# A change to a kernel

A Trainium2 kernel in Tile for eight cores. Each change is traced through the code before it is run; then its result is given, and at the end why.

## The inputs

From the reference program:

~~~python
kernel_name = 'mk_seq_preln_d1_jaxref_r4_57722a'
~~~

The reference program's inputs, by name, type and shape, before any split over the cores:

~~~text
L0_attn_y_all: bfloat16 [2, 2048, 256]
L0_attn_Wq: bfloat16 [256, 256]
L0_attn_bq: bfloat16 [256]
L0_attn_Wk: bfloat16 [256, 256]
L0_attn_bk: bfloat16 [256]
L0_attn_Wv: bfloat16 [256, 256]
L0_attn_bv: bfloat16 [256]
L0_attn_Wo: bfloat16 [256, 256]
L0_attn_bo: bfloat16 [256]
L0_ffn_W_r: bfloat16 [256, 256]
L0_ffn_W_k: bfloat16 [256, 256]
L0_ffn_W_v: bfloat16 [256, 256]
L0_ffn_mu_r: bfloat16 [256]
L0_ffn_mu_k: bfloat16 [256]
~~~

## The kernel

This version passes the check below.

~~~python
import contextlib
import concourse.bass as bass
import concourse.tile as tile
from concourse import mybir
from concourse.libnrt import PhysicalAddress, get_dma_mask_from_physical, logical_to_physical_core_id
from concourse.masks import make_identity
F32 = mybir.dt.float32
BF16 = mybir.dt.bfloat16
ALU = mybir.AluOpType
ACTF = mybir.ActivationFunctionType
AX = mybir.AxisListType
POOL = mybir.EngineType.Pool
T = 2048
D = 256
EPS = 1e-5
NEG = -1e30
SHIFT = 20.0
GROUP = [list(range(8))]
def input_shard_spec():
    return {"L0_attn_y_all": ("core_a", None, None)}
def rank_phys(arm, r):
    lg = arm.logical - arm.logical % 8 + r
    phys = logical_to_physical_core_id(lg % 128, arm.node_id_4, trn_type="TRN2")
    return PhysicalAddress.from_phys(phys), get_dma_mask_from_physical(arm.pa.phys, phys)
def kernel(tc, ins, outs):
    nc = tc.nc
    x = ins["L0_attn_y_all"]
    out = outs[0]
    pid = nc.partition_id()
    c = pid % 4
    b4 = (pid // 4) * 4
    with contextlib.ExitStack() as ctx:
        const = ctx.enter_context(tc.sbuf_pool(name="const", bufs=1))
        work = ctx.enter_context(tc.sbuf_pool(name="work", bufs=4))
        psS = ctx.enter_context(tc.psum_pool(name="psS", bufs=3))
        psA = ctx.enter_context(tc.psum_pool(name="psA", bufs=3))
        psC = ctx.enter_context(tc.psum_pool(name="psC", bufs=2))
        def wtile(n, shape=(128, 2, D), dt=BF16):
            return const.tile(list(shape), dt, name=n)
        halo = [wtile(f"halo{s}", (128, 2, 8, 2)) for s in range(4)]
        fin = [wtile(f"fin{s}", (128, 8, D)) for s in range(4)]
        cc = ctx.enter_context(
            tc.collective(replica_groups=GROUP, shared_outs=[t[:, 1] for t in halo] + [t[:] for t in fin], sems=8)
        )
        ET = mybir.EngineType
        ctx.enter_context(tc.manual_schedule(engines={ET.PE, ET.Activation, ET.DVE, ET.Pool, ET.SP}))
        x_sb = wtile("x_sb", (128, 4, 4, D))
        xv = x[0].rearrange("(s u p) d -> p s u d", p=128, u=4)
        w = {}
        def load_x(t, eng, s=slice(0, 4)):
            eng.dma_start(out=x_sb[:, s, t, :], in_=xv[:, s, bass.ds((c + t) % 4, 1), :].rearrange("p s u d -> p s (u d)"))
        def load_w(n, eng):
            w[n] = wtile(n)
            eng.dma_start(out=w[n][:], in_=ins["L0_" + n][:, :].rearrange("(h p) d -> p h d", p=128))
        vecs = wtile("vecs", (1, 5, D))
        def load_vec(i, n, eng):
            eng.dma_start(out=vecs[:, i, :], in_=ins["L0_" + n][:].rearrange("(o d) -> o d", o=1))
        load_w("attn_Wq", nc.scalar)
        load_w("attn_Wk", nc.scalar)
        load_vec(0, "attn_bq", nc.scalar)
        load_x(0, nc.sync, slice(0, 2))
        load_x(0, nc.sync, slice(2, 4))
        for t in range(1, 4):
            load_x(t, nc.sync)
        for n in ["attn_Wv", "attn_Wo", "ffn_W_r", "ffn_W_k", "ffn_W_v"]:
            load_w(n, nc.sync)
        nc.scalar.preload_act_table_set("exp_and_others")
        ones = wtile("ones", (128, 512))
        nc.vector.memset(ones[:], 1.0)
        ident = wtile("ident", (128, 128))
        make_identity(nc, ident[:])
        tri = wtile("tri", (128, 128))
        nc.gpsimd.memset(tri[:], 0.0)
        nc.gpsimd.affine_select(out=tri[:], in_=tri[:], compare_op=ALU.is_ge, fill=NEG,
                                base=0, pattern=[[1, 128]], channel_multiplier=-1)
        for i, n in enumerate(["attn_bv", "attn_bo", "ffn_mu_r", "ffn_mu_k"]):
            load_vec(1 + i, n, nc.gpsimd)
        sht = wtile("sht", (128, 1), F32)
        nc.vector.memset(sht[:], -SHIFT)
        nhalf = wtile("nhalf", (128, 4), F32)
        nc.vector.memset(nhalf[:], -0.5)
        yT = wtile("yT", (128, 2, 4, 129))
        step = wtile("step", (128, 7 * 128))
        nc.vector.memset(step[:, 0:512], NEG)
        nc.vector.memset(step[:, 512:], 0.0)
        far = wtile("far", (128, 4, 128))
        nc.vector.tensor_copy(far[:].rearrange("p t i -> p (t i)"), step[:, bass.ds(c * 128, 512)])
        prev = b4 + (c + 3) % 4
        notfirst = (c + 3) // 4
        nc.vector.memset(halo[0][:, 0], 0.0)
        warm = psC.tile([128, 512], F32, tag="c", name="warm")
        def spin(n):
            for i in range(n):
                nc.tensor.matmul(warm[:], lhsT=ones[:, 0:128], rhs=ones[:], start=True, stop=True)
        cp_act, cp_dve = nc.scalar.copy, nc.vector.tensor_copy
        def transposed(dst, src, eng):
            pt = psA.tile([128, 2, D], BF16, tag="a", name="wt")
            for h in range(2):
                for g in range(2):
                    nc.tensor.transpose(pt[:, g, h * 128:(h + 1) * 128], src[:, h, g * 128:(g + 1) * 128], ident[:])
            eng(dst[:], pt[:])
        xn = wtile("xn", (128, 4, 4, D))
        xnT = wtile("xnT", (128, 2, 4, 4, 128))
        ln = {}
        def stats(g, tiles):
            mv = wtile("mv" + g, (128, len(tiles), 2), F32)
            sts = []
            for s, t in tiles:
                st = work.tile([128, 6], F32, tag="st", name="st", bufs=8)
                nc.vector.bn_stats(st[:], x_sb[:, s, t, :])
                sts.append(st)
            for i, st in enumerate(sts):
                nc.vector.bn_aggr(mv[:, i, :], st[:])
            ln[g] = [tiles, mv]
        def rstd(g):
            tiles, mv = ln[g]
            n = len(tiles)
            rs = wtile("rs" + g, (128, n), F32)
            nc.vector.tensor_scalar(rs[:], mv[:, :, 1], EPS, 1.0, op0=ALU.add, op1=ALU.mult)
            nc.gpsimd.tensor_tensor(rs[:], rs[:], nhalf[:, 0:n], op=ALU.pow)
            ln[g].append(rs)
        def norm(g):
            tiles, mv, rs = ln[g]
            for i, (s, t) in enumerate(tiles):
                nc.vector.tensor_scalar(xn[:, s, t, :], x_sb[:, s, t, :], mv[:, i, 0:1], rs[:, i:i + 1],
                                        op0=ALU.subtract, op1=ALU.mult)
        def turn(g, dst, eng):
            tiles = ln[g][0]
            pt = psA.tile([128, 2, len(tiles), 128], BF16, tag="a", name="xt")
            for i, (s, t) in enumerate(tiles):
                for h in range(2):
                    nc.tensor.transpose(pt[:, h, i, :], xn[:, s, t, h * 128:(h + 1) * 128], ident[:])
            eng(dst, pt[:])
        def keystats(j):
            stats(f"k{j}", [(j, t) for t in (1, 2, 3)])
        def keyturn(j, eng):
            turn(f"k{j}", xnT[:, :, j, 1:4, :], eng)
        wqT, wkT, wvT = wtile("wqT"), wtile("wkT"), wtile("wvT")
        wqk, wvo = wtile("wqk"), wtile("wvo")
        colv, mu1 = wtile("colv", (128, 8), F32), wtile("mu1", (128, 4), F32)
        bqc = wtile("bqc", (128, 2))
        tq = wtile("tq", (128, 2), F32)
        def columns(p, i):
            for h in range(2):
                nc.tensor.matmul(p[:, h:h + 1], lhsT=vecs[:, i, h * 128:(h + 1) * 128], rhs=ones[0:1, 0:1], start=True, stop=True)
        def prep_q():
            p = psA.tile([128, 2, D], F32, tag="a", name="pqk")
            for m in range(2):
                for k in range(2):
                    nc.tensor.matmul(p[:, m, :], lhsT=wqT[:, k, m * 128:(m + 1) * 128], rhs=wkT[:, k, :],
                                     start=(k == 0), stop=(k == 1))
            nc.scalar.activation(wqk[:], p[:], ACTF.Copy, scale=1.0 / 16)
        def prep_tq(pv):
            for m in range(2):
                for k in range(2):
                    nc.tensor.matmul(pv[:, 2 + m:3 + m], lhsT=wkT[:, k, m * 128:(m + 1) * 128], rhs=bqc[:, k:k + 1],
                                     start=(k == 0), stop=(k == 1))
            nc.scalar.activation(tq[:], pv[:, 2:4], ACTF.Copy, scale=1.0 / 16)
        def prep_vo():
            p = psA.tile([128, 2, D], F32, tag="a", name="pvo")
            for m in range(2):
                for k in range(2):
                    nc.tensor.matmul(p[:, m, :], lhsT=wvT[:, k, m * 128:(m + 1) * 128], rhs=w["attn_Wo"][:, k, :],
                                     start=(k == 0), stop=(k == 1))
            nc.scalar.copy(wvo[:], p[:])
        xb = wtile("xb", (128, 4, D), F32)
        bvo = wtile("bvo", (128, D), F32)
        bvr = wtile("bvr", (128, 2, 128))
        def prep_cols():
            pv = psA.tile([128, 8], F32, tag="a", name="pv")
            for i in range(4):
                columns(pv[:, 2 * i:2 * i + 2], i + 1)
            nc.vector.tensor_copy(colv[:], pv[:])
            nc.vector.tensor_scalar(mu1[:], colv[:, 4:8], -1.0, 1.0, op0=ALU.mult, op1=ALU.add)
            for k in range(2):
                nc.gpsimd.tensor_scalar(bvr[:, k, :], ones[:, 0:128], colv[:, k:k + 1], 1.0, op0=ALU.mult, op1=ALU.mult)
        def prep_bias():
            p = psA.tile([128, D], F32, tag="a", name="pbv")
            for k in range(2):
                nc.tensor.matmul(p[:], lhsT=bvr[:, k, :], rhs=w["attn_Wo"][:, k, :], start=(k == 0), stop=False)
            nc.tensor.matmul(p[:], lhsT=ones[0:1, 0:128], rhs=vecs[:, 2, :], start=False, stop=True)
            nc.scalar.copy(bvo[:], p[:])
        def residual(*slots):
            for s in slots:
                nc.gpsimd.tensor_tensor(xb[:, s, :], x_sb[:, s, 0, :], bvo[:], op=ALU.add)
        wr1, wr2, wk1, wk2, wv2 = (wtile(n) for n in ("wr1", "wr2", "wk1", "wk2", "wv2"))
        def prep_mu(n, d1, d2, o):
            pt = psA.tile([128, 2, D], BF16, tag="a", name="wt")
            for h in range(2):
                for g in range(2):
                    nc.tensor.transpose(pt[:, g, h * 128:(h + 1) * 128], w[n][:, h, g * 128:(g + 1) * 128], ident[:])
            for h in range(2):
                nc.scalar.activation(d1[:, h, :], pt[:, h, :], ACTF.Copy, scale=colv[:, 4 + o + h:5 + o + h])
                nc.scalar.activation(d2[:, h, :], pt[:, h, :], ACTF.Copy, scale=mu1[:, o + h:o + h + 1])
        aT = wtile("aT", (128, 2, 512))
        x1 = wtile("x1", (128, 4, D), F32)
        def queries(i):
            cols = slice(256 * i, 256 * i + 256)
            for m in range(2):
                if 2 * i + m < 3:
                    p = psS.tile([128, 256], F32, tag="s", name="pa")
                else:
                    p = psA.tile([128, 256], F32, tag="a", name="pa")
                for h in range(2):
                    nc.tensor.matmul(p[:], lhsT=wqk[:, h, m * 128:(m + 1) * 128], rhs=xnT[:, h, 2 * i:2 * i + 2, 0, :],
                                     start=(h == 0), stop=(h == 1))
                if m:
                    nc.vector.tensor_scalar(aT[:, m, cols], p[:], tq[:, m:m + 1], 0.0, op0=ALU.add, op1=ALU.add)
                else:
                    nc.scalar.activation(aT[:, m, cols], p[:], ACTF.Identity, bias=tq[:, m:m + 1])
        pT = [wtile(f"pT{j}", (128, 4, (4 - j) * 128)) for j in range(4)]
        def scores(j, t0, per):
            n = (4 - j) * 128
            ps = psS.tile([128, per, n], F32, tag="s", name="ps")
            for i in range(per):
                t = t0 + i
                for h in range(2):
                    nc.tensor.matmul(ps[:, i, :], lhsT=xnT[:, h, j, t, :], rhs=aT[:, h, j * 128:512],
                                     start=(i == 0 and h == 0), stop=False)
                if t == 0:
                    nc.tensor.matmul(ps[:, i, 0:128], lhsT=ident[:], rhs=tri[:], start=False, stop=(i == per - 1))
                else:
                    nc.tensor.matmul(ps[:, i, 0:128], lhsT=ident[:], rhs=far[:, t, :], start=False, stop=(i == per - 1))
            nc.scalar.activation(pT[j][:, t0:t0 + per, :], ps[:], ACTF.Exp, bias=sht[:])
        pcs = {}
        def context(s, j0, j1, ts=(0, 1, 2, 3)):
            if s not in pcs:
                pcs[s] = [psC.tile([128, 257], F32, tag="c", name="pc"), 0]
            pc, k = pcs[s]
            for j in range(j0, j1):
                for t in ts:
                    pt = pT[j][:, t, (s - j) * 128:(s - j + 1) * 128]
                    for h in range(2):
                        nc.tensor.matmul(pc[:, h * 128:(h + 1) * 128], lhsT=xn[:, j, t, h * 128:(h + 1) * 128], rhs=pt,
                                         start=(k == 0 and h == 0), stop=False)
                    k += 1
                    nc.tensor.matmul(pc[:, 256:257], lhsT=pt, rhs=ones[:, 0:1], start=False, stop=(k == 4 * s + 4))
            pcs[s][1] = k
        po, ys = {}, {}
        def post_a(s):
            pc = pcs[s][0]
            cT = work.tile([128, 2, 128], BF16, tag="cT", name="cT")
            nc.scalar.copy(cT[:], pc[:, 0:256].rearrange("p (h i) -> p h i", h=2))
            rl = work.tile([128, 1], F32, tag="rl", name="rl")
            nc.scalar.copy(rl[:], pc[:, 256:257])
            nc.vector.reciprocal(rl[:], rl[:])
            po[s] = cT, rl
        def post_b(s):
            cT, rl = po[s]
            p = psA.tile([128, D], F32, tag="a", name="po")
            for h in range(2):
                nc.tensor.matmul(p[:], lhsT=cT[:, h, :], rhs=wvo[:, h, :], start=(h == 0), stop=(h == 1))
            nc.vector.scalar_tensor_tensor(x1[:, s, :], p[:], rl[:], xb[:, s, :], op0=ALU.mult, op1=ALU.add)
            st = work.tile([128, 6], F32, tag="st1", name="st1")
            nc.vector.bn_stats(st[:], x1[:, s, :])
            mv = work.tile([128, 2], F32, tag="mv1", name="mv1")
            nc.vector.bn_aggr(mv[:], st[:])
            rs = work.tile([128, 1], F32, tag="rs1", name="rs1")
            nc.vector.tensor_scalar(rs[:], mv[:, 1:2], EPS, 1.0, op0=ALU.add, op1=ALU.mult)
            nc.gpsimd.tensor_tensor(rs[:], rs[:], nhalf[:, 0:1], op=ALU.pow)
            ys[s] = mv, rs
        def post_y(s):
            mv, rs = ys[s]
            y = work.tile([128, D], BF16, tag="y", name="y")
            nc.vector.tensor_scalar(y[:], x1[:, s, :], mv[:, 0:1], rs[:], op0=ALU.subtract, op1=ALU.mult)
            ys[s] = y
        def post_c(s):
            pt = psA.tile([128, 2, 128], BF16, tag="a", name="yt")
            for h in range(2):
                nc.tensor.transpose(pt[:, h, :], ys[s][:, h * 128:(h + 1) * 128], ident[:])
            send = work.tile([128, 2], BF16, tag="send", name="send")
            nc.scalar.copy(send[:], pt[:, :, 127])
            nc.scalar.copy(yT[:, :, s, 1:129], pt[:])
            incs[s] = cc.remote_dma_broadcast_einops(halo[s][:, 1], send[:], remote_sem=cc.sems[4 + s], repeat="R p h -> S p R h")
        ff, ths, incs = {}, {}, {}
        def halo_wait(s):
            cc.wait_inc(cc.sems[4 + s], incs[s], acquire=[halo[s][:, 1]])
        def halo_in(s):
            nc.vector.tensor_copy(
                yT[:, :, s, 0:1],
                halo[s][:, bass.ds(notfirst, 1), bass.ds(prev, 1), :].rearrange("p a r h -> p h (a r)"))
            if s < 3:
                nc.vector.tensor_copy(halo[s + 1][:, 0], halo[s][:, 1])
        def ff_k(s, part):
            if part == 0:
                ff[s] = psA.tile([128, 2, 128], F32, tag="a", name="pk")
            p, wt = ff[s], (wk1, wk2)[part]
            for f in range(2):
                for h in range(2):
                    nc.tensor.matmul(p[:, f, :], lhsT=wt[:, h, f * 128:(f + 1) * 128], rhs=yT[:, h, s, 1 - part:129 - part],
                                     start=(part == 0 and f == 0 and h == 0), stop=(part == 1 and f == 1 and h == 1))
            if part == 1:
                rk = work.tile([128, 2, 128], BF16, tag="rk", name="rk")
                nc.scalar.activation(rk[:], p[:], ACTF.Relu)
                ff[s] = [rk]
        def ff_sq(s):
            rk, = ff[s]
            ka = work.tile([128, 2, 128], BF16, tag="ka", name="ka")
            nc.vector.tensor_tensor(ka[:], rk[:], rk[:], op=ALU.mult)
            ff[s] = [ka]
        def ff_r(s, part):
            if part == 0:
                ths[s] = psS.tile([128, D], F32, tag="s", name="pr_")
            p, wt = ths[s], (wr1, wr2)[part]
            for h in range(2):
                nc.tensor.matmul(p[:], lhsT=yT[:, h, s, 1 - part:129 - part], rhs=wt[:, h, :],
                                 start=(part == 0 and h == 0), stop=(part == 1 and h == 1))
            if part == 1:
                th = work.tile([128, D], F32, tag="th", name="th")
                nc.scalar.activation(th[:], p[:], ACTF.Tanh, scale=0.5)
                ths[s] = th
        def ff_v(s):
            ka, = ff[s]
            p = psC.tile([128, D], F32, tag="c", name="pv_")
            for f in range(2):
                nc.tensor.matmul(p[:], lhsT=ka[:, f, :], rhs=wv2[:, f, :], start=(f == 0), stop=(f == 1))
            ff[s] = p
        def ff_o(s):
            p, th = ff[s], ths[s]
            o = work.tile([128, D], F32, tag="o", name="o")
            nc.vector.scalar_tensor_tensor(o[:], th[:], 1.0, p[:], op0=ALU.add, op1=ALU.mult)
            ob = work.tile([128, D], BF16, tag="ob", name="ob", bufs=4)
            nc.vector.tensor_tensor(ob[:], o[:], x1[:, s, :], op=ALU.add)
            ff[s] = ob
        def send_out(s):
            ob = ff[s]
            ov = out[:, :, :].rearrange("b (s c p) e -> s p b c e", s=4, c=4)[s]
            nc.sync.dma_start(out=ov[:, 0, 0, :], in_=ob[:], cond=(pid == 0))
            for arm in tc.SwitchCoreId([POOL], n=256):
                r = arm.logical % 8
                if r == 0:
                    cc.wait_entry_barrier(synchronizes=[fin[s][:]])
                    cc.wait_inc(cc.sems[s], 3 * 16 + 4 * 8, acquire=[fin[s][:]])
                else:
                    pa, m = rank_phys(arm, 0)
                    cc.remote_dma(fin[s][:, r, :], ob[:], remote_sem=cc.sems[s], pid=pa.pnc,
                                  routing_id=pa.rid, dma_engine_mask=m)
            nc.sync.dma_start(out=ov[:, 0, 1:4, :], in_=fin[s][:, 1:4, :], cond=(pid == 0))
            nc.sync.dma_start(out=ov[:, 1, :, :], in_=fin[s][:, 4:8, :], cond=(pid == 0))
        spin(4)
        transposed(wqT, w["attn_Wq"], cp_act)
        transposed(wkT, w["attn_Wk"], cp_act)
        pvq = psA.tile([128, 4], F32, tag="a", name="pvq")
        columns(pvq, 0)
        nc.scalar.copy(bqc[:], pvq[:, 0:2])
        spin(2)
        stats("oa", [(0, 0), (1, 0)])
        rstd("oa")
        stats("ob", [(2, 0), (3, 0)])
        rstd("ob")
        prep_q()
        prep_tq(pvq)
        spin(1)
        norm("oa")
        turn("oa", xnT[:, :, 0:2, 0, :], cp_act)
        norm("ob")
        turn("ob", xnT[:, :, 2:4, 0, :], cp_act)
        keystats(0)
        rstd("k0")
        queries(0)
        queries(1)
        scores(0, 0, 1)
        norm("k0")
        scores(1, 0, 1)
        keystats(1)
        rstd("k1")
        scores(2, 0, 1)
        keyturn(0, cp_act)
        prep_cols()
        scores(3, 0, 1)
        transposed(wvT, w["attn_Wv"], cp_act)
        keystats(2)
        rstd("k2")
        scores(0, 1, 1)
        prep_vo()
        scores(0, 2, 1)
        norm("k1")
        prep_bias()
        residual(0)
        scores(0, 3, 1)
        keyturn(1, cp_act)
        keystats(3)
        rstd("k3")
        context(0, 0, 1)
        norm("k2")
        residual(1)
        scores(1, 1, 1)
        post_a(0)
        scores(1, 2, 1)
        keyturn(2, cp_dve)
        post_b(0)
        scores(1, 3, 1)
        context(1, 0, 1)
        norm("k3")
        scores(2, 1, 2)
        post_y(0)
        context(1, 1, 2)
        post_a(1)
        keyturn(3, cp_dve)
        scores(2, 3, 1)
        post_b(1)
        context(2, 0, 1)
        post_c(0)
        halo_wait(0)
        residual(2, 3)
        scores(3, 1, 3)
        context(2, 1, 2)
        post_y(1)
        context(2, 2, 3)
        post_a(2)
        prep_mu("ffn_W_k", wk1, wk2, 2)
        post_c(1)
        halo_wait(1)
        context(3, 0, 1)
        post_b(2)
        prep_mu("ffn_W_r", wr1, wr2, 0)
        context(3, 1, 2)
        halo_in(0)
        transposed(wv2, w["ffn_W_v"], lambda o, i: nc.scalar.activation(o, i, ACTF.Copy, scale=0.5))
        post_y(2)
        context(3, 2, 3)
        post_c(2)
        halo_wait(2)
        context(3, 3, 4)
        post_a(3)
        ff_k(0, 0)
        ff_k(0, 1)
        post_b(3)
        ff_sq(0)
        ff_r(0, 0)
        ff_r(0, 1)
        halo_in(1)
        ff_k(1, 0)
        ff_k(1, 1)
        ff_v(0)
        ff_r(1, 0)
        ff_r(1, 1)
        post_y(3)
        post_c(3)
        halo_in(2)
        ff_o(0)
        send_out(0)
        ff_sq(1)
        ff_v(1)
        ff_k(2, 0)
        ff_k(2, 1)
        ff_o(1)
        send_out(1)
        ff_r(2, 0)
        ff_r(2, 1)
        ff_sq(2)
        ff_k(3, 0)
        ff_r(3, 0)
        ff_v(2)
        ff_o(2)
        send_out(2)
        halo_wait(3)
        halo_in(3)
        ff_k(3, 1)
        ff_r(3, 1)
        ff_sq(3)
        ff_v(3)
        ff_o(3)
        send_out(3)
~~~

## The check

Each version is built for the chip and then run in the instruction-level simulator with its race detector on. The run must end, and the outputs must be finite and agree with the reference within bounds. A version can fail by a data race, a semaphore race, a deadlock, NaN or inf, wrong values, a read of memory that it has not written, or a refusal by the build. The simulator fills memory that was never written with NaN and refuses most reads of bytes that still belong to an earlier tile. Tile gives a tile its slot at its first write; tiles of one tag take their slots in the order in which the code first writes them, while other ready work may be reordered; a deadlock over slots is found when the kernel is built.

## Change 1, to the kernel above

~~~diff
--- before.py
+++ after.py
@@ -28,7 +28,6 @@
     out = outs[0]
     pid = nc.partition_id()
     c = pid % 4
-    b4 = (pid // 4) * 4
     with contextlib.ExitStack() as ctx:
         const = ctx.enter_context(tc.sbuf_pool(name="const", bufs=1))
         work = ctx.enter_context(tc.sbuf_pool(name="work", bufs=4))
@@ -37,10 +36,10 @@
         psC = ctx.enter_context(tc.psum_pool(name="psC", bufs=2))
         def wtile(n, shape=(128, 2, D), dt=BF16):
             return const.tile(list(shape), dt, name=n)
-        halo = [wtile(f"halo{s}", (128, 2, 8, 2)) for s in range(4)]
+        yT = wtile("yT", (128, 2, 4, 129))
         fin = [wtile(f"fin{s}", (128, 8, D)) for s in range(4)]
         cc = ctx.enter_context(
-            tc.collective(replica_groups=GROUP, shared_outs=[t[:, 1] for t in halo] + [t[:] for t in fin], sems=8)
+            tc.collective(replica_groups=GROUP, shared_outs=[yT[:, :, s, 0:1] for s in range(4)] + [t[:] for t in fin], sems=8)
         )
         ET = mybir.EngineType
         ctx.enter_context(tc.manual_schedule(engines={ET.PE, ET.Activation, ET.DVE, ET.Pool, ET.SP}))
@@ -79,15 +78,13 @@
         nc.vector.memset(sht[:], -SHIFT)
         nhalf = wtile("nhalf", (128, 4), F32)
         nc.vector.memset(nhalf[:], -0.5)
-        yT = wtile("yT", (128, 2, 4, 129))
         step = wtile("step", (128, 7 * 128))
         nc.vector.memset(step[:, 0:512], NEG)
         nc.vector.memset(step[:, 512:], 0.0)
         far = wtile("far", (128, 4, 128))
         nc.vector.tensor_copy(far[:].rearrange("p t i -> p (t i)"), step[:, bass.ds(c * 128, 512)])
-        prev = b4 + (c + 3) % 4
-        notfirst = (c + 3) // 4
-        nc.vector.memset(halo[0][:, 0], 0.0)
+        nosend = wtile("nosend", (128, 2))
+        nc.vector.memset(nosend[:], 0.0)
         warm = psC.tile([128, 512], F32, tag="c", name="warm")
         def spin(n):
             for i in range(n):
@@ -268,19 +265,20 @@
             pt = psA.tile([128, 2, 128], BF16, tag="a", name="yt")
             for h in range(2):
                 nc.tensor.transpose(pt[:, h, :], ys[s][:, h * 128:(h + 1) * 128], ident[:])
-            send = work.tile([128, 2], BF16, tag="send", name="send")
+            send = wtile(f"send{s}", (128, 2))
             nc.scalar.copy(send[:], pt[:, :, 127])
             nc.scalar.copy(yT[:, :, s, 1:129], pt[:])
-            incs[s] = cc.remote_dma_broadcast_einops(halo[s][:, 1], send[:], remote_sem=cc.sems[4 + s], repeat="R p h -> S p R h")
-        ff, ths, incs = {}, {}, {}
+            sends[s] = send
+        ff, ths, sends = {}, {}, {-1: nosend}
+        def halo_send(s):
+            for arm in tc.SwitchCoreId([POOL], n=256):
+                r = arm.logical % 8
+                pa, m = rank_phys(arm, r - r % 4 + (r + 1) % 4)
+                assert bin(m).count("1") == 16
+                cc.remote_dma(yT[:, :, s, 0:1], sends[s - r % 4 // 3][:].rearrange("p (h o) -> p h o", o=1),
+                              remote_sem=cc.sems[4 + s], pid=pa.pnc, routing_id=pa.rid, dma_engine_mask=m)
         def halo_wait(s):
-            cc.wait_inc(cc.sems[4 + s], incs[s], acquire=[halo[s][:, 1]])
-        def halo_in(s):
-            nc.vector.tensor_copy(
-                yT[:, :, s, 0:1],
-                halo[s][:, bass.ds(notfirst, 1), bass.ds(prev, 1), :].rearrange("p a r h -> p h (a r)"))
-            if s < 3:
-                nc.vector.tensor_copy(halo[s + 1][:, 0], halo[s][:, 1])
+            cc.wait_inc(cc.sems[4 + s], 16, acquire=[yT[:, :, s, 0:1]])
         def ff_k(s, part):
             if part == 0:
                 ff[s] = psA.tile([128, 2, 128], F32, tag="a", name="pk")
@@ -401,43 +399,43 @@
         post_b(1)
         context(2, 0, 1)
         post_c(0)
+        residual(2, 3)
+        halo_send(0)
         halo_wait(0)
-        residual(2, 3)
         scores(3, 1, 3)
         context(2, 1, 2)
         post_y(1)
         context(2, 2, 3)
         post_a(2)
+        post_c(1)
         prep_mu("ffn_W_k", wk1, wk2, 2)
-        post_c(1)
+        halo_send(1)
         halo_wait(1)
         context(3, 0, 1)
         post_b(2)
+        context(3, 1, 3)
+        post_y(2)
         prep_mu("ffn_W_r", wr1, wr2, 0)
-        context(3, 1, 2)
-        halo_in(0)
-        transposed(wv2, w["ffn_W_v"], lambda o, i: nc.scalar.activation(o, i, ACTF.Copy, scale=0.5))
-        post_y(2)
-        context(3, 2, 3)
-        post_c(2)
-        halo_wait(2)
         context(3, 3, 4)
         post_a(3)
+        post_c(2)
+        halo_send(2)
+        halo_wait(2)
         ff_k(0, 0)
         ff_k(0, 1)
         post_b(3)
         ff_sq(0)
+        transposed(wv2, w["ffn_W_v"], lambda o, i: nc.scalar.activation(o, i, ACTF.Copy, scale=0.5))
         ff_r(0, 0)
         ff_r(0, 1)
-        halo_in(1)
         ff_k(1, 0)
         ff_k(1, 1)
+        post_y(3)
         ff_v(0)
+        post_c(3)
+        halo_send(3)
         ff_r(1, 0)
         ff_r(1, 1)
-        post_y(3)
-        post_c(3)
-        halo_in(2)
         ff_o(0)
         send_out(0)
         ff_sq(1)
@@ -455,7 +453,6 @@
         ff_o(2)
         send_out(2)
         halo_wait(3)
-        halo_in(3)
         ff_k(3, 1)
         ff_r(3, 1)
         ff_sq(3)
~~~

### Trace

1. Diff in order:
 - `b4`, `prev`, `notfirst` and the memset of `halo[0][:, 0]` go.
 - `halo` goes. `yT` (128,2,4,129) is created earlier, and its column 0 of each slot becomes a shared output.
 - `nosend` (128,2) is new and zeroed on VectorE.
 - `send` moves from the `work` pool to four constants `send{s}`, kept in `sends`.
 - `halo_send` is new: one `cc.remote_dma` per core on Pool to a ring neighbour, on `cc.sems[4 + s]`. `halo_wait` waits for 16. `halo_in` goes.
 - The tail is reordered: `residual(2, 3)`, `post_c(1..3)`, `post_y(2..3)`, both `prep_mu` calls, `transposed(wv2, ...)`, and `context(3, 1, 3)` merged. Tags "a", "s", "c" are affected.

2. Does each core get the right token? `x` is viewed as (s u p), and slot t=0 is u = c, so core c at slot s holds tokens 512s+128c to +127. Its predecessor is core c-1 at slot s, or core 3 at slot s-1 when c = 0.
 - The target is `r - r % 4 + (r + 1) % 4`: r=0→1, r=2→3, r=3→0, r=4→5, r=7→4.
 - The source index `s - r % 4 // 3` parses as s - ((r%4)//3): 0 for r%4 in 0..2 and 1 for 3.
 - At s=0, r=3 sends `sends[-1]`, the zeros. At s=1 it sends `sends[0]`; at s=3, `sends[2]`.
 The removed code selected `halo[s][:, 0]` for c = 0, which held the previous slot's data, with zeros at s=0. The values match, and each batch stays in its own group of four.

3. Are names present and bytes written before use? `sends` is bound before the first `post_c`. The call order is post_c(0), halo_send(0), post_c(1), halo_send(1), post_c(2), halo_send(2), post_c(3), halo_send(3), so `sends[s]` and `sends[s-1]` both exist at each trace. `nc.scalar.copy(send[:], pt[:, :, 127])` fills each tile, and `nc.vector.memset(nosend[:], 0.0)` fills the zero one. Each send tile is written once, so no reuse can overtake an outgoing DMA.

4. Shapes: `yT[:, :, s, 0:1]` is [128,2,1], and the source rearranged with o=1 is [128,2,1]. Both are bf16, with partitions in dim 0. The destination steps 516 elements between the two h values, inside a row of 1032. Both elements lie in bounds: at s=3 they are 387 and 903.

5. Could a two-byte write disturb column 1, which ScalarE writes locally? The Trainium skill's SBUF page says that DMAs into SBUF write exactly the intended bytes at element-aligned addresses, bf16 two bytes past a word boundary included. The DMA page does mention read-modify-write below 512 B as a line-rate matter; taken with the SBUF measurement, the byte sets are disjoint. ScalarE writes columns 1..128 and the remote DMA column 0. No local instruction writes column 0 any more.

6. Semaphore: `sems[4+s]` on a core now has exactly one remote source. Is its increment 16? The passing `3 * 16 + 4 * 8` fits a mask with 16 engines inside the group of four and 8 across groups. Ring edges 0→1, 1→2, 2→3, 3→0 and 4→5…7→4 all stay inside a group, and `assert bin(m).count("1") == 16` stops the build on any other count. The mask function's body is not printed, so the assertion is a small build risk. With 16 as the only total, no other increment can meet the wait, and the DMA page says that only the full count means that all data landed.

7. Can a remote write reach a core that is not ready? The removed broadcast may have been where the entry barrier was taken. `send_out` uses `wait_entry_barrier` explicitly only on r == 0, the arm that makes no `remote_dma`; the sending arms call `cc.remote_dma` bare. In `halo_send` every core is a sender naming the same slice that it receives. The body of `remote_dma` is left out, so whether it waits for the barrier itself is not visible. On a receiver, nothing local touches column 0 before its wait. This stays as uncertainty, not as a finding.

8. Are readers ordered after arrival? `halo_wait` has `acquire=[yT[:, :, s, 0:1]]`. `ff_k(s, 1)` and `ff_r(s, 1)` read columns 0:128, which include it; part 0 reads 1:129. In the code halo_wait(0), (1), (2) precede ff_k(0,0), and halo_wait(3) precedes ff_k(3,1). Each reader follows its acquire.

9. Pool order across cores: send(0), wait(0), send(1), wait(1), pow for post_b(2), send(2), wait(2), pow for post_b(3), send(3), send_out(0), (1), (2), wait(3), send_out(3).
 - Does send(1) depend on something behind it? It needs post_y(1), whose pow came before send(0).
 - send(2) needs pow(2), which is ahead of it. send(3) needs pow(3), also ahead.
 - Every core issues send(s) before wait(s), so the ring closes without a circular wait.
 - Core 0's blocking wait in send_out(2) needs peers' slot 2 only, and its own halo sends 0..3 are already issued.
 - `residual(2, 3)` sits ahead of send(0) and needs `bvo`, written long before.

10. TensorE, ScalarE and VectorE order: post_y(2) on VectorE waits for pow(2), hence wait(1), hence a neighbour's post_c(1), which lies earlier on every engine. post_c(2) follows post_y(2), and post_c(3) follows post_y(3), which follows post_b(3). wk1/wk2 are filled before ff_k(0,0), wr1/wr2 before ff_r(0,0), and wv2 before ff_v(0). No read overtakes its writer.

11. Slots.
 - Tag "a" (3), from post_c(1): yt1, wt, po2, wt, yt2, pk0, po3, wt, pk1, yt3, pk2, pk3. Each is drained by instructions issued before the third later tile is first written; pk0 and pk1 finish in the following call.
 - Tag "c" (2): pc2 is drained at post_a(2) before context(3,0,1), which takes the slot pc1 left at post_a(1). pv_0 takes pc2's slot. pv_1 is written after post_a(3) and ff_o(0), pv_2 after ff_o(1).
 - Tag "s": each pr_ closes by its tanh, and pr_3 is the last.
 No tile waits on later code.

12. Accumulation: pc3 counts k over (3,0,1), (3,1,3), (3,3,4) = 4+8+4 = 16, so stop falls at 4*3+4. start occurs only at k=0, h=0, which agrees with the PSUM page's idiom for accumulation groups open at once in one bank: `first_mm` only on the first matmul issued there.

13. Weighing: no certain fault was found. The riskiest new access is the remote write into column 0 of `yT`, closed by `cc.wait_inc(cc.sems[4 + s], 16, acquire=[yT[:, :, s, 0:1]])` and by the single 16-engine sender. What is left is the unseen barrier handling in `remote_dma` and whether the builder accepts strided shared outputs. The forecast is a pass.

Verdict before the run: it passes the check (chance of passing: 76 in 100).

### Result

The version was refused by the build.

~~~text
AssertionError: expected contiguous dims after the partition dim: ap=[[1032, 128], [516, 2], [1, 1]]
~~~

## Trying a fix

The build wants each access pattern it checks to be contiguous after the partition dim. The printed pattern has a row step of 1032 over 128 partitions, then step 516 count 2, then step 1 count 1. In `yT` (128, 2, 4, 129) a row is 2*4*129 = 1032 elements and one h is 4*129 = 516, so `yT[:, :, s, 0:1]` gives exactly these numbers. Change 1 put that slice in `shared_outs` and made it the destination of `cc.remote_dma`; the removed `t[:, 1]` was one run of 16. Step 13 left this open. A repair can put the two h values of column 0 side by side. Moving h innermost, in one tile per slot, does so and still lands the token directly beside the local columns, without the local copy that a separate landing tile would need.

~~~diff
--- before.py
+++ after.py
@@ -37,8 +37,8 @@
         def wtile(n, shape=(128, 2, D), dt=BF16):
             return const.tile(list(shape), dt, name=n)
-        yT = wtile("yT", (128, 2, 4, 129))
+        yT = [wtile(f"yT{s}", (128, 129, 2)) for s in range(4)]
         fin = [wtile(f"fin{s}", (128, 8, D)) for s in range(4)]
         cc = ctx.enter_context(
-            tc.collective(replica_groups=GROUP, shared_outs=[yT[:, :, s, 0:1] for s in range(4)] + [t[:] for t in fin], sems=8)
+            tc.collective(replica_groups=GROUP, shared_outs=[t[:, 0] for t in yT] + [t[:] for t in fin], sems=8)
         )
         ET = mybir.EngineType
@@ -268,5 +268,5 @@
             send = wtile(f"send{s}", (128, 2))
             nc.scalar.copy(send[:], pt[:, :, 127])
-            nc.scalar.copy(yT[:, :, s, 1:129], pt[:])
+            nc.scalar.copy(yT[s][:, 1:129, :].rearrange("p i h -> p h i"), pt[:])
             sends[s] = send
         ff, ths, sends = {}, {}, {-1: nosend}
@@ -276,8 +276,8 @@
                 pa, m = rank_phys(arm, r - r % 4 + (r + 1) % 4)
                 assert bin(m).count("1") == 16
-                cc.remote_dma(yT[:, :, s, 0:1], sends[s - r % 4 // 3][:].rearrange("p (h o) -> p h o", o=1),
+                cc.remote_dma(yT[s][:, 0], sends[s - r % 4 // 3][:],
                               remote_sem=cc.sems[4 + s], pid=pa.pnc, routing_id=pa.rid, dma_engine_mask=m)
         def halo_wait(s):
-            cc.wait_inc(cc.sems[4 + s], 16, acquire=[yT[:, :, s, 0:1]])
+            cc.wait_inc(cc.sems[4 + s], 16, acquire=[yT[s][:, 0]])
         def ff_k(s, part):
             if part == 0:
@@ -286,5 +286,5 @@
             for f in range(2):
                 for h in range(2):
-                    nc.tensor.matmul(p[:, f, :], lhsT=wt[:, h, f * 128:(f + 1) * 128], rhs=yT[:, h, s, 1 - part:129 - part],
+                    nc.tensor.matmul(p[:, f, :], lhsT=wt[:, h, f * 128:(f + 1) * 128], rhs=yT[s][:, 1 - part:129 - part, h],
                                      start=(part == 0 and f == 0 and h == 0), stop=(part == 1 and f == 1 and h == 1))
             if part == 1:
@@ -302,5 +302,5 @@
             p, wt = ths[s], (wr1, wr2)[part]
             for h in range(2):
-                nc.tensor.matmul(p[:], lhsT=yT[:, h, s, 1 - part:129 - part], rhs=wt[:, h, :],
+                nc.tensor.matmul(p[:], lhsT=yT[s][:, 1 - part:129 - part, h], rhs=wt[:, h, :],
                                  start=(part == 0 and h == 0), stop=(part == 1 and h == 1))
             if part == 1:
~~~

Each shared slice becomes step 258 over 128 partitions, then step 1 count 2, which is contiguous. The four tiles hold 4*258 = 1032 elements as before. ScalarE fills columns 1..128 through a permuted view, and the matmuls read every second element of one h, so the values stay. The first fault hid what the engine mask count, the entry barrier and a four-byte landing slice bring; these stay open and hold the chance down. Chance of passing: 70 in 100.

The patched version passed the check.

The run confirms that the build accepts slices with the two h values side by side, that the 16-engine assertion holds, and that outputs and race detector are clean; the patched version was not run on a chip. The patch cures the fault for the check and keeps the direct landing in `yT`, without `halo_in`. It gives up unit step: the matmuls read and ScalarE writes `yT` with step 2. Splitting `yT` into four tiles was not tested alone.

## Why change 1 failed

The rule that decides the case comes from the build's own assertion: an operand that reaches this check has to be one contiguous run after the partition dim. Lying in bounds is not enough. The message does not name the call.

Before the change the rule was kept: `t[:, 1]` of a `halo` tile was one run, and `t[:]` of `fin` is a whole tile.

On a chip. The build refuses this version, so no program exists and nothing reaches a chip.

The trace in hindsight. Step 4 went wrong. It worked out "The destination steps 516 elements between the two h values" and closed on "Both elements lie in bounds", assuming that any in-bounds strided slice may be a shared output and a remote destination. Comparing shapes would have raised the question: `t[:, 1]`, `t[:]` and `fin[s][:, r, :]` are each one run per partition, and the removed `halo_in`, besides choosing the predecessor's column, made the strided write into `yT` locally. Step 13 named "whether the builder accepts strided shared outputs" as one of two things left, yet no step pursued it.

The 16-engine count of step 6 held in the patched version. The barrier handling left open in step 7 drew no report there.

Steps 9 and 10 are also wrong about waiting. By default `cc.wait_inc` executes nothing and holds no engine; later accesses to the `acquire=` buffers wait. So Pool is not held at wait(1), "Core 0's blocking wait" is not one, and post_y(2) does not depend on a neighbour's post_c(1) through it. The finding of no circular wait does not suffer.

To carry over. When a change makes a slice of a larger tile a collective's shared output or remote destination, write out its steps after the partition dim: this builder refused one that was not contiguous there, although it lay in bounds.
